# A change to a kernel

A Trainium2 kernel in Tile for eight cores. Each change is traced through the code before it is run; then its result is given, and at the end why.

## The inputs

From the reference program:

~~~python
kernel_name = 'mk_conv_attn_hybrid_d2_conv_nchw256_52d0c3'
~~~

The reference program's inputs, by name, type and shape, before any split over the cores:

~~~text
x: bfloat16 [1, 256, 48, 48]
L0_conv_Wq: bfloat16 [256, 256]
L0_conv_bq: bfloat16 [256]
L0_conv_Wk: bfloat16 [256, 256]
L0_conv_bk: bfloat16 [256]
L0_conv_Wv: bfloat16 [256, 256]
L0_conv_bv: bfloat16 [256]
L0_conv_Wo: bfloat16 [256, 256]
L0_conv_bo: bfloat16 [256]
L1_attn_W0: bfloat16 [256, 256]
L1_attn_b0: bfloat16 [256]
L1_attn_Ws: bfloat16 [256, 64]
L1_attn_bs: bfloat16 [64]
L1_attn_Wqkv: bfloat16 [256, 768]
L1_attn_bqkv: bfloat16 [768]
L1_attn_Wout: bfloat16 [256, 256]
L1_attn_bout: bfloat16 [256]
L1_ffn_Wg: bfloat16 [256, 8]
L1_ffn_bg: bfloat16 [8]
L1_ffn_W1: bfloat16 [8, 256, 1024]
L1_ffn_b1: bfloat16 [8, 1024]
L1_ffn_W2: bfloat16 [8, 1024, 256]
L1_ffn_b2: bfloat16 [8, 256]
~~~

## The kernel

This version passes the check below. Parts that the changes do not touch are left out, as marked.

~~~python
from contextlib import ExitStack
import concourse.bass as bass
import concourse.tile as tile
from concourse import mybir
from concourse.masks import make_identity
ACT = mybir.ActivationFunctionType
ALU = mybir.AluOpType
AX = mybir.AxisListType
F32 = mybir.dt.float32
BF = mybir.dt.bfloat16
I32 = mybir.dt.int32
U32 = mybir.dt.uint32
PSUM = bass.MemoryType.PSUM
GROUPS = [list(range(8))]
NPX = 2304
CAP = 128
LIMIT = 2.0 * (8.0 * 60.0) ** 2 / 1.05
T = 288
NQ = 1152
TT = 96
QT = 9
NSLOT = 81
SH = 256
XCH = ((0, 448, 288), (448, 704, 448), (1152, 704, 448), (1856, 448, 288))
def input_shard_spec():
    return {}
def kernel(tc, ins, outs):
    nc = tc.nc
    X = ins["x"].rearrange("a c h w -> (a c) (h w)")
    OUT = outs[0].rearrange("a c h w -> (a c) (h w)")
    w = {k: ins[k][:] for k in ins}
    def vec(name):
        return w[name].rearrange("(a n) -> a n", a=1)
    with tc.tile_pool(name="const", bufs=1) as cp, tc.tile_pool(name="work", bufs=1) as wk, tc.tile_pool(name="psT", bufs=1, space=PSUM) as pt:
        def pj(shape, dt=F32):
            return pt.tile(shape, dt, name="pj", tag="pj")
        dum = wk.tile([1, 2], F32, name="dum")
        nc.vector.memset(dum[:], 0.0)
        nc.scalar.activation(dum[:, 1:2], dum[:, 0:1], ACT.Exp)
        rows_e = cp.tile([6, 128], BF, name="rows_e")
        nc.scalar.dma_start(out=rows_e[0:2, :], in_=w["L0_conv_bk"].rearrange("(a n) -> a n", n=128))
        nc.scalar.dma_start(out=rows_e[2:6, :].rearrange("p (d n) -> p d n", d=2), in_=w["L0_conv_bq"].rearrange("(a b n) -> a b n", b=1, n=64).broadcast_to([4, 2, 64]))
        bvb = cp.tile([128, 256], BF, name="bvb")
        nc.scalar.dma_start(out=bvb[:], in_=vec("L0_conv_bv").broadcast_to([128, 256]))
        nhalf = cp.tile([128, 3, 1], F32, name="nhalf")
        nc.vector.memset(nhalf[:], -0.5)
        xs = cp.tile([128, 2, NPX], BF, name="xs")
        for off, n, a in XCH:
            nc.sync.dma_start(out=xs[:, :, off:off + n], in_=X[:, off:off + n].rearrange("(k p) n -> p k n", p=128))
        wz = cp.tile([128, 512], BF, name="wz")
        nc.vector.memset(wz[:], 0.0)
        idb = cp.tile([128, 128], BF, name="idb")
        make_identity(nc, idb[:])
        gm = cp.tile([128, 16, 8], F32, name="gm")
# ... lines 55 to 57 left out
        def load2(name, n, eng):
            t = cp.tile([128, 2, n], BF, name="ld_" + name)
            eng.dma_start(out=t[:], in_=w[name].rearrange("(k p) n -> p k n", p=128))
            return t
# ... lines 62 to 65 left out
        gmb = cp.tile([128, 128], F32, name="gmb")
        nc.gpsimd.tensor_scalar_mul(gmb[:], gm[:].rearrange("p a b -> p (a b)"), (NPX - n_act) / NPX)
        pid = nc.sync.partition_id()
        xo = cp.tile([128, 2, T], BF, name="xo")
        nc.sync.dma_start(out=xo[:], in_=X[:, bass.ds(pid * T, T)].rearrange("(k p) n -> p k n", p=128))
        xk = cp.tile([128, 2, SH], BF, name="xk")
        nc.sync.dma_start(out=xk[:], in_=X[:, bass.ds(pid * SH + SH, SH)].rearrange("(k p) n -> p k n", p=128))
        ones = cp.tile([128, 128], BF, name="ones")
        nc.gpsimd.memset(ones[:], 1.0)
        one_r = cp.tile([1, T], BF, name="one_r")
        nc.gpsimd.memset(one_r[:], 1.0)
        kvo = cp.tile([128, 2, 516], BF, name="kvo")
        kva = cp.tile([128, 18, 516], BF, name="kva")
        kvs, kvg = kva[:, 0:2], [kva[:, 2:10], kva[:, 10:18]]
        def vview(t, i):
            return t[:, i, 256:516].rearrange("p (h d) -> p h d", h=4)
# ... lines 82 to 86 left out
        ws_n = load2("L1_attn_Ws", 64, nc.sync)
        wqkv_n = load2("L1_attn_Wqkv", 768, nc.sync)
        wout_n = load2("L1_attn_Wout", 256, nc.sync)
        wg_n = load2("L1_ffn_Wg", 8, nc.sync)
        rows = cp.tile([66, 128], BF, name="rows")
        nc.sync.dma_start(out=rows[0:64, :], in_=w["L1_ffn_b1"].rearrange("e (a n) -> (e a) n", n=128))
        nc.sync.dma_start(out=rows[64:66, :], in_=w["L1_attn_b0"].rearrange("(a n) -> a n", n=128))
        def loadrow(name, n):
            t = cp.tile([1, n], BF, name="row_" + name)
            nc.sync.dma_start(out=t[:], in_=vec(name))
            return t
        bo_r = loadrow("L0_conv_bo", 256)
        bout_r = loadrow("L1_attn_bout", 256)
        bs_r = loadrow("L1_attn_bs", 64)
        bqkv_r = loadrow("L1_attn_bqkv", 768)
        bgb = cp.tile([TT, 8], BF, name="bgb")
        nc.sync.dma_start(out=bgb[:], in_=vec("L1_ffn_bg").broadcast_to([TT, 8]))
        b2n = cp.tile([8, 256], BF, name="b2n")
        nc.sync.dma_start(out=b2n[:], in_=w["L1_ffn_b2"])
        w1 = cp.tile([128, 8, 2, 1024], BF, name="w1")
        w2 = cp.tile([128, 8, 8, 256], BF, name="w2")
        junk = wk.tile([128, 512], BF, name="junk")
        stc = wk.tile([128, 4], F32, name="stc")
        aacc = [wk.tile([128, 2], F32, name="aacc%d" % c) for c in range(len(XCH) - 1)] + [stc[:, 2:4]]
        nblk = sum((n + 511) // 512 for _, n, _ in XCH)
        b0st = wk.tile([128, nblk, 6], F32, name="b0st")
        b1st = wk.tile([128, len(XCH), 6], F32, name="b1st")
        st1 = wk.tile([128, 2], F32, name="st1")
        xn = cp.tile([128, 2, 2 * SH + T], BF, name="xn")
        qd = cp.tile([128, QT, 4, 32], BF, name="qd")
        qdf = qd[:].rearrange("p t h n -> p (t h n)")
        wqT = cp.tile([128, 2, 4, 128], BF, name="wqT")
        wkT = cp.tile([128, 2, 256], BF, name="wkT")
        wvT = cp.tile([128, 2, 256], BF, name="wvT")
        woT = cp.tile([128, 2, 256], BF, name="woT")
        w0T = cp.tile([128, 2, 256], BF, name="w0T")
        cole = cp.tile([128, 6], F32, name="cole")
        cols = cp.tile([128, 64], F32, name="cols")
        b0c = cp.tile([128, 2], BF, name="b0c")
        wsr = cp.tile([128, 2, 64], BF, name="wsr")
        wsf = cp.tile([128, 2, 64], BF, name="wsf")
        wgf = cp.tile([128, 2, 8], BF, name="wgf")
        bws = cp.tile([1, 64], BF, name="bws")
        bwsb = cp.tile([TT, 64], F32, name="bwsb")
        wq2 = cp.tile([128, 2, 768], BF, name="wq2")
        bq2r = cp.tile([1, 768], BF, name="bq2r")
        woutm = cp.tile([128, 2, 4, 256], BF, name="woutm")
        mask4 = cp.tile([128, 4, 64], BF, name="mask4")
        osb = wk.tile([128, QT, 64], BF, name="osb")
        sel0 = cp.tile([8, 128], BF, name="sel0")
        iot = cp.tile([TT, 3, 8], F32, name="iot")
        cap = cp.tile([TT, CAP], BF, name="cap")
        ut = cp.tile([TT, TT], BF, name="ut")
        idw = cp.tile([TT, 3, TT + 8], BF, name="idw")
        idf = cp.tile([128, 128], F32, name="idf")
        engines = {mybir.EngineType.PE, mybir.EngineType.Activation, mybir.EngineType.DVE}
        po_ = tc.tile_pool(name="psO", bufs=1, space=PSUM, side="right")
        po = po_.__enter__()
        with tc.tile_pool(name="psA", bufs=2, space=PSUM) as pa, tc.tile_pool(name="pexp", bufs=7) as pe:
            def big(shape=(128, 2, 512), dt=F32):
                return pa.tile(list(shape), dt, name="s", tag="s")
            def warm(n, ps, rhs):
                for _ in range(n):
                    nc.tensor.matmul(ps[:, 0, 0:rhs.shape[-1]], wz[:, 0:128], rhs, start=True, stop=True)
            def transpose_w(dst, src, eng, ps):
                for co in range(2):
                    for ci in range(2):
                        nc.tensor.transpose(ps[:, ci, co * 128:(co + 1) * 128], src[:, co, ci * 128:(ci + 1) * 128], idb[:])
                eng(dst[:], ps[:])
            def proj_k(ps, off, co):
                for k in range(2):
                    nc.tensor.matmul(ps, wkT[:, k, co * 128:(co + 1) * 128], xn[:, k, off:off + SH], start=k == 0, stop=k == 1)
            def evac_k(dst, ps, co, eng):
                out, in_ = dst[:, :, co * 128:(co + 1) * 128], ps.rearrange("p (a n) -> p a n", a=2)
                if eng is nc.scalar:
                    nc.scalar.activation(out, in_, ACT.Identity, bias=cole[:, co:co + 1])
                else:
                    eng.tensor_scalar_add(out, in_, cole[:, co:co + 1])
            def proj_v(dst, ps, off):
                for i in range(2):
                    for k in range(2):
                        nc.tensor.matmul(ps[:, i * 256:(i + 1) * 256], xn[:, k, off + i * 128:off + (i + 1) * 128], wvT[:, k, :], start=k == 0, stop=k == 1)
                for i in range(2):
                    nc.vector.tensor_tensor(vview(dst, i)[:, :, 0:64], ps[:, i * 256:(i + 1) * 256].rearrange("p (h d) -> p h d", h=4), bvb[:].rearrange("p (h d) -> p h d", h=4), ALU.add)
# ... lines 171 to 185 left out
            def key_tile(i):
                return kva[:, i, :]
            ss = {}
            def ob(b, shape=(128, 512), dt=F32):
                return po.tile(list(shape), dt, name="o%d" % b, tag="o%d" % b)
            with tc.manual_schedule(engines=engines):
# ... lines 192 to 222 left out
                gs = wk.tile([128, 2, 2], F32, name="gs")
                ve = wk.tile([128, 2, 1], F32, name="gve")
                gr = wk.tile([128, 2, 1], F32, name="gr")
# ... lines 226 to 235 left out
                gm_ = wk.tile([128, 2, 1], F32, name="gnm")
# ... lines 237 to 294 left out
            def wo_T():
                wop = wk.tile([128, 2, 256], BF, name="wop")
                for co in range(2):
                    nc.vector.tensor_copy(wop[:, co, :].rearrange("p (m a d) -> p m a d", a=2, m=2), wo_n[:, co, :].rearrange("p (a m d) -> p m a d", a=2, m=2))
                ps = pj([128, 2, 256], BF)
                for co in range(2):
                    for m in range(2):
                        nc.tensor.transpose(ps[:, m, co * 128:(co + 1) * 128], wop[:, co, m * 128:(m + 1) * 128], idb[:])
                nc.vector.tensor_copy(woT[:], ps[:])
            ksq = xs[:].rearrange("p k n -> p (k n)").rearrange("p (i n) -> p i n", n=256)
            qsq = wk.tile([128, NQ], BF, name="qsq")
            halves = cp.tile([128, 2], BF, name="halves")
            flag = wk.tile([1, 1], I32, name="flag")
            nrm = wk.tile([128, 2], F32, name="nrm")
            nps = []
            def squares():
                nc.gpsimd.memset(halves[:], 0.0)
                for r in range(2):
                    nc.gpsimd.memset(halves[r * 64:(r + 1) * 64, r:r + 1], 1.0)
                nc.gpsimd.tensor_tensor(qsq[:], qdf, qdf, ALU.mult)
                nc.gpsimd.tensor_tensor(ksq[:, 0:2], kvs[:, :, 0:256], kvs[:, :, 0:256], ALU.mult)
                for a in range(2):
                    nc.gpsimd.tensor_tensor(ksq[:, 2 + 8 * a:10 + 8 * a], kvg[a][:, :, 0:256], kvg[a][:, :, 0:256], ALU.mult)
            def norms(part):
                if part == 0:
                    nps.append(pj([128, 128]))
                    for t in range(QT):
                        nc.tensor.matmul(nps[0][:, 72 + t:73 + t], qsq[:, t * 128:(t + 1) * 128], ones[:, 0:1], start=True, stop=True)
                for i in range(6 * part, 6 * part + 6):
                    for co in range(2):
                        nc.tensor.matmul(nps[0][:, 4 * i + 2 * co:4 * i + 2 * co + 2], ksq[:, i, co * 128:(co + 1) * 128], halves[:], start=True, stop=True)
                if part == 2:
                    nc.vector.tensor_reduce(nrm[:, 0:1], nps[0][:, 0:72], AX.X, ALU.max)
                    nc.vector.tensor_reduce(nrm[:, 1:2], nps[0][:, 72:81], AX.X, ALU.max)
            def bound():
                ps = pj([1, 2, 128])
                for c in range(2):
                    nc.tensor.matmul(ps[:, c, :], nrm[:, c:c + 1], idf[:], start=True, stop=True)
                m2 = wk.tile([1, 2, 1], F32, name="m2")
                nc.vector.tensor_reduce(m2[:], ps[:], AX.X, ALU.max)
                pr = wk.tile([1, 1], F32, name="pr")
                nc.vector.tensor_tensor(pr[:], m2[:, 0, :], m2[:, 1, :], ALU.mult)
                nc.vector.tensor_single_scalar(flag[:], pr[:], LIMIT, ALU.is_le)
            def fold_s():
                ps = pj([128, 2, 64])
                for c in range(2):
                    for k in range(2):
                        nc.tensor.matmul(ps[:, c, :], w0T[:, k, c * 128:(c + 1) * 128], ws_n[:, k, :], start=k == 0, stop=k == 1)
                nc.vector.tensor_copy(wsr[:], ps[:])
            def center(dst, src, n):
                ps = pj([128, 1, n])
                for k in range(2):
                    nc.tensor.matmul(ps[:, 0, :], ones[:], src[:, k, :], start=k == 0, stop=k == 1)
                nc.vector.scalar_tensor_tensor(dst[:], ps[:].broadcast_to([128, 2, n]), -1.0 / 256, src[:], ALU.mult, ALU.add)
            def fold_bs():
                ps = pj([1, 64])
                for k in range(2):
                    nc.tensor.matmul(ps[:], b0c[:, k:k + 1], ws_n[:, k, :], start=k == 0, stop=k == 1)
                nc.vector.tensor_tensor(bws[:], ps[:], bs_r[:], ALU.add)
                ps = pj([TT, 64])
                nc.tensor.matmul(ps[:], ones[0:1, 0:TT], bws[:], start=True, stop=True)
                nc.vector.tensor_copy(bwsb[:], ps[:])
            def fold_qkv(c, m):
                ps = pj([128, 384])
                for k in range(2):
                    nc.tensor.matmul(ps[:], w0T[:, k, c * 128:(c + 1) * 128], wqkv_n[:, k, m * 384:(m + 1) * 384], start=k == 0, stop=k == 1)
                nc.vector.tensor_copy(wq2[:, c, m * 384:(m + 1) * 384], ps[:])
            def fold_bq(m):
                ps = pj([1, 384])
                for k in range(2):
                    nc.tensor.matmul(ps[:], b0c[:, k:k + 1], wqkv_n[:, k, m * 384:(m + 1) * 384], start=k == 0, stop=k == 1)
                nc.vector.tensor_tensor(bq2r[:, m * 384:(m + 1) * 384], ps[:], bqkv_r[:, m * 384:(m + 1) * 384], ALU.add)
            def late_cols():
                ps = pj([128, 66], BF)
                nc.tensor.transpose(ps[:], rows[:], idb[:66, :66])
                nc.vector.tensor_copy(cols[:], ps[:, 0:64])
                nc.vector.tensor_copy(b0c[:], ps[:, 64:66])
            def late_const():
                make_identity(nc, idf[:])
                nc.gpsimd.memset(mask4[:], 1.0)
                nc.gpsimd.affine_select(out=mask4[:], in_=mask4[:], compare_op=ALU.is_ge, fill=0.0, base=0, pattern=[[-32, 4], [0, 64]], channel_multiplier=1)
                nc.gpsimd.affine_select(out=mask4[:], in_=mask4[:], compare_op=ALU.is_ge, fill=0.0, base=31, pattern=[[32, 4], [0, 64]], channel_multiplier=-1)
                nc.gpsimd.memset(woutm[:], 0.0)
                for b in range(4):
                    r = slice(b * 32, b * 32 + 32)
                    nc.gpsimd.tensor_copy(woutm[r, :, b, :], wout_n[r, :, :])
                nc.gpsimd.memset(sel0[:], 0.0)
                nc.gpsimd.memset(sel0[0:1, :], 1.0)
                iot_i = cp.tile([TT, 8], I32, name="iot_i")
                nc.gpsimd.iota(iot_i[:], pattern=[[1, 8]], base=0, channel_multiplier=0)
                for i in range(3):
                    nc.gpsimd.tensor_copy(iot[:, i, :], iot_i[:])
                cap_i = cp.tile([TT, CAP], I32, name="cap_i")
                nc.gpsimd.iota(cap_i[:], pattern=[[1, CAP]], base=1, channel_multiplier=0)
                nc.gpsimd.tensor_copy(cap[:], cap_i[:])
                nc.gpsimd.memset(ut[:], 1.0)
                nc.gpsimd.affine_select(out=ut[:], in_=ut[:], compare_op=ALU.is_gt, fill=0.0, base=0, pattern=[[1, TT]], channel_multiplier=-1)
                for i in range(3):
                    nc.gpsimd.tensor_copy(idw[:, i, 0:TT], idb[0:TT, 0:TT])
            work[14] = [squares]
            for t in range(3):
                work[66 + t] = [lambda t=t: norms(t)]
            work[70] = [bound]
            late = [late_cols, late_const, wo_T, lambda: transpose_w(w0T, w0_n, nc.vector.tensor_copy, pj([128, 2, 256], BF)), fold_s, lambda: center(wsf, wsr, 64), fold_bs, lambda: center(wgf, wg_n, 8)]
            late += [lambda c=c, m=m: fold_qkv(c, m) for c in range(2) for m in range(2)] + [lambda: fold_bq(0), lambda: fold_bq(1)]
            for i, f in enumerate(late):
                work.setdefault(12 + 4 * i, []).append(f)
            with tc.manual_schedule(engines=engines):
                for n in range(NSLOT):
                    p = pe.tile([128, 2, 512], BF, name="p")
# ... lines 405 to 411 left out
            with tc.If(safe < 1):
                mx = wk.tile([128, QT, 1], F32, name="gmx")
                mt = wk.tile([128, QT, 1], F32, name="gmt")
                nc.vector.memset(mx[:], -3.0e38)
                kc = wk.tile([128, 1, 256], BF, name="kc")
# ... lines 417 to 425 left out
                nm = wk.tile([128, 2, 64], BF, name="nm")
# ... lines 427 to 431 left out
                nmt = wk.tile([128, 1, 128], BF, name="nmt")
                nc.vector.tensor_copy(nmt[:, 0, :], ps[:])
                pick = wk.tile([128, QT, 128], BF, name="pick")
# ... lines 435 to 441 left out
                kh = wk.tile([128, 1, 128], BF, name="kh")
                vh = wk.tile([128, 1, 130], BF, name="vh")
                with tc.For_i(0, 18, 1) as t:
                    with tc.For_i(0, 2, 1) as co:
                        nc.vector.tensor_copy(kh[:], kva[:, bass.ds(t, 1), bass.ds(co * 128, 128)])
                        nc.vector.tensor_copy(vh[:], kva[:, bass.ds(t, 1), bass.ds(co * 130 + 256, 130)])
                        for c in (0, 4, 8):
# ... lines 449 to 455 left out
                            p = pe.tile([128, 2, 512], BF, name="p")
# ... lines 457 to 462 left out
        with tc.tile_pool(name="psU", bufs=1, space=PSUM) as pu, tc.tile_pool(name="ffn", bufs=2) as fp, ExitStack() as late_pools:
            tk = [pu.tile([128, 512], F32, name="tk%d" % i, tag="tk%d" % i) for i in range(2)]
            accs = [pj([128, 512]), pu.tile([128, 512], F32, name="pu", tag="pu")]
            turns = {"m": 0, "h": 0}
            def pm(shape, dt=F32):
                return pb.tile(shape, dt, name="m", tag="m")
            def ph(shape, dt=F32):
                turns["p"] = turns.get("p", 0) + 1
                return (pu, pb)[turns["p"] % 2].tile(shape, dt, name="hp", tag="hp", bufs=1)
            def warm2(n, ps=None):
                if ps is None:
                    ps = ph([128, 256])[:]
                for _ in range(n):
                    nc.tensor.matmul(ps, wz[:, 0:128], wz[:, 0:256], start=True, stop=True)
            def ti(i):
                return tk[i // 2][0:TT, (i % 2) * 256:(i % 2) * 256 + 256]
            def tok(i):
                return slice(i * TT, (i + 1) * TT)
            def add_t(i, lhsT, rhs, stop=False):
                nc.tensor.matmul(ti(i), lhsT, rhs, start=False, stop=stop, skip_group_check=True)
            def add_c(c, lhsT, rhs, start=False):
                nc.tensor.matmul(accs[c][:, 0:T], lhsT, rhs, start=start, stop=False, skip_group_check=True)
            def stats(st, mv, r, split=False):
                def fin(i):
                    if split and i == 2:
                        nc.vector.tensor_tensor(r[:, i, :], mv[:, i, 0:1], mv[:, i, 0:1], ALU.mult)
                        nc.vector.scalar_tensor_tensor(r[:, i, :], mv[:, i, 1:2], 1e-5, r[:, i, :], ALU.add, ALU.subtract)
                    else:
                        nc.vector.bn_aggr(mv[:, i, :], st[:, i, :])
                        nc.vector.tensor_scalar_add(r[:, i, :], mv[:, i, 1:2], 1e-5)
                    nc.gpsimd.tensor_tensor(r[:, i, :], r[:, i, :], nhalf[0:TT, i, :], ALU.pow)
# ... lines 494 to 502 left out
                fin(2)
            def turn(dst, src, eng, i, pool):
                ps = pool([128, 2, TT], BF)
                for k in range(2):
                    nc.tensor.transpose(ps[:, k, :], src[:, i, k * 128:(k + 1) * 128], idb[:TT, :TT])
                return lambda: eng(dst[:, :, tok(i)], ps[:])
            vcopy, scopy = nc.vector.tensor_copy, nc.scalar.copy
            with tc.manual_schedule(engines=engines):
                for i in range(3):
                    for k in range(2):
                        nc.tensor.matmul(ti(i)[:, k * 128:(k + 1) * 128], xo[:, k, tok(i)], idb[:], start=(i % 2 == 0 and k == 0), stop=False, skip_group_check=True)
                    add_t(i, ones[0:1, 0:TT], bo_r[:])
                rd = wk.tile([128, QT, 1], F32, name="rd")
                os_ = wk.tile([128, 7, 65], F32, name="os")
# ... lines 517 to 519 left out
                nc.vector.tensor_tensor(os_[:].rearrange(f), o[0][:, 0:455], os_[:].rearrange(f), ALU.add)
                nc.vector.reciprocal(rd[:, 0:7], os_[:, :, 64:65])
                nc.vector.reciprocal(rd[:, 7:9], o2[:, :, 64:65])
                nc.vector.tensor_tensor(osb[:, 0:7], os_[:, :, 0:64], rd[:, 0:7].broadcast_to([128, 7, 64]), ALU.mult)
                nc.vector.tensor_tensor(osb[:, 7:9], o2[:, :, 0:64], rd[:, 7:9].broadcast_to([128, 2, 64]), ALU.mult)
            po_.__exit__(None, None, None)
            pb = late_pools.enter_context(tc.tile_pool(name="psB", bufs=2, space=PSUM, side="right"))
            with tc.manual_schedule(engines=engines):
                oT = wk.tile([128, 2, QT, 32], BF, name="oT")
                for i in range(3):
                    ps = (pm, pm, ph)[i]([128, 3, 2, 32])
                    for t in range(3):
                        for a in range(2):
                            nc.tensor.matmul(ps[a * 64:(a + 1) * 64, t].rearrange("p m n -> p (m n)"), osb[:, 3 * i + t, :], idb[:, a * 64:(a + 1) * 64], start=True, stop=True)
                    (vcopy, scopy, vcopy)[i](oT[:, :, 3 * i:3 * i + 3, :].rearrange("p m t n -> p t m n"), ps[:])
                for c in range(2):
                    add_c(c, idb[:], xo[:, c, :], start=True)
                    add_c(c, bo_r[:, c * 128:(c + 1) * 128], one_r[:])
                for i in range(3):
                    for k in range(2):
                        add_t(i, oT[:, k, 3 * i:3 * i + 3, :].rearrange("p t n -> p (t n)"), woT[:, k, :])
                for c in range(2):
                    for k in range(2):
                        add_c(c, woT[:, k, c * 128:(c + 1) * 128], oT[:, k].rearrange("p t n -> p (t n)"))
                st1_ = wk.tile([TT, 3, 6], F32, name="ln1s")
                mv1 = wk.tile([TT, 3, 2], F32, name="ln1m")
                r1 = wk.tile([TT, 3, 1], F32, name="ln1r")
                stats(st1_, mv1, r1)
                x1 = wk.tile([TT, 3, 256], BF, name="x1")
                tT = wk.tile([128, 2, T], BF, name="tT")
                sl = wk.tile([TT, 3, 64], F32, name="sl")
                mx = wk.tile([TT, 3, 1], F32, name="mx")
                se = wk.tile([TT, 3, 64], BF, name="se")
                sm = wk.tile([TT, 3, 1], F32, name="sm")
                smr = wk.tile([TT, 3, 1], F32, name="smr")
                sw = wk.tile([TT, 3, 64], BF, name="sw")
                swr = wk.tile([TT, 3, 64], BF, name="swr")
# ... lines 557 to 565 left out
                for i in range(3):
                    nc.vector.scalar_tensor_tensor(sl[:, i, :], ps[:, i, :], r1[:, i, :], bwsb[:], ALU.mult, ALU.add)
                    nc.vector.tensor_reduce(mx[:, i, :], sl[:, i, :], AX.X, ALU.max, negate=True)
                    nc.scalar.activation(se[:, i, :], sl[:, i, :], ACT.Exp, bias=mx[:, i, :], accum_out=sm[:, i, :])
                for i in range(3):
                    add_t(i, ones[0:1, 0:TT], bout_r[:])
                for c in range(2):
                    add_c(c, bout_r[:, c * 128:(c + 1) * 128], one_r[:])
                warm2(8)
                zp = pm([128, 3, 64])
                for i in range(3):
# ... lines 577 to 580 left out
                    for c in (2, 0, 1):
                        lhsT = ones[0:TT, :] if c == 2 else x1[:, i, c * 128:(c + 1) * 128]
                        nc.tensor.matmul(zp[:, c, :], lhsT, (sw if c == 2 else swr)[:, i, :], start=i == 0 and c == 2, stop=i == 2 and c == 1, skip_group_check=True)
                    warm2(2)
                zs = wk.tile([128, 192], BF, name="zs")
                vcopy(zs[:], zp[:].rearrange("p a b -> p (a b)"))
                zall = wk.tile([128, 8, 192], BF, name="zall")
                with tc.collective(replica_groups=GROUPS, shared_outs=[zall[:]], sems=1) as cc:
# ... lines 589 to 591 left out
                swT = wk.tile([64, T], BF, name="swT")
# ... lines 593 to 602 left out
                den = wk.tile([128, 64], F32, name="den")
                nc.vector.tensor_scalar_add(den[:], dsum[:], 1e-9)
                zb = wk.tile([128, 2, 64], BF, name="zb")
                scopy(zb[:], zsum[:])
                db = wk.tile([1, 64], BF, name="db")
                scopy(db[:], dsum[0:1, :])
                rden = wk.tile([128, 1, 64], F32, name="rden")
                nc.vector.reciprocal(rden[:, 0, :], den[:])
                mr = wk.tile([128, 4, 64], F32, name="mr")
                nc.vector.tensor_tensor(mr[:], mask4[:], rden[:].broadcast_to([128, 4, 64]), ALU.mult)
                warm2(2)
                def qkv(j, pool):
                    ps = pool([128, 2, 64])
                    for n in range(2):
                        m = slice((2 * j + n) * 128, (2 * j + n + 1) * 128)
                        for k in range(2):
                            nc.tensor.matmul(ps[:, n, :], wq2[:, k, m], zb[:, k, :], start=k == 0, stop=False)
                        nc.tensor.matmul(ps[:, n, :], bq2r[:, m], db[:], start=False, stop=True)
                    return ps
                qps_, kps, vps = qkv(0, ph), qkv(1, pm), qkv(2, pm)
                kT2 = wk.tile([128, 2, 64], BF, name="kT2")
                qm = wk.tile([128, 2, 4, 64], BF, name="qm")
# ... lines 625 to 632 left out
                vT = wk.tile([128, 2, 64], BF, name="vT")
                nc.vector.tensor_tensor(vT[:], vps[:], rden[:].broadcast_to([128, 2, 64]), ALU.mult)
                vw = wk.tile([128, 2, 2, 256], BF, name="vw")
# ... lines 636 to 642 left out
                smx = wk.tile([128, 4, 1], F32, name="smx")
                nc.vector.tensor_reduce(smx[:], sc[:], AX.X, ALU.max)
                sd = wk.tile([128, 4, 64], F32, name="sd")
# ... lines 646 to 650 left out
                sz = wk.tile([128, 4, 1], F32, name="sz")
                nc.vector.tensor_reduce(sz[:], sd[:], AX.X, ALU.add)
                nc.vector.reciprocal(sz[:], sz[:])
                sa = wk.tile([128, 4, 64], BF, name="sa")
                nc.vector.tensor_tensor(sa[:], sd[:], sz[:].broadcast_to([128, 4, 64]), ALU.mult)
                warm2(10)
                aT = wk.tile([128, 2, 128], BF, name="aT")
# ... lines 658 to 663 left out
                for g in range(2):
                    for n in range(2):
                        nc.tensor.matmul(mp[:], aT[:, g, n * 64:(n + 1) * 64], vw[:, g, n, :], start=g == 0 and n == 0, stop=g == 1 and n == 1)
                ms = wk.tile([64, 256], BF, name="ms")
                vcopy(ms[:], mp[:])
                warm2(3)
                for i in range(3):
                    add_t(i, swT[:, tok(i)], ms[:], stop=i > 0)
                for c in range(2):
                    add_c(c, ms[:, c * 128:(c + 1) * 128], swT[:])
                st2_ = wk.tile([TT, 3, 6], F32, name="ln2s")
                mv2 = wk.tile([TT, 3, 2], F32, name="ln2m")
                r2 = wk.tile([TT, 3, 1], F32, name="ln2r")
# ... lines 677 to 685 left out
                x2 = wk.tile([TT, 3, 256], BF, name="x2")
                x2T = wk.tile([128, 2, T], BF, name="x2T")
                nmr = wk.tile([TT, 1], F32, name="nmr")
# ... lines 689 to 701 left out
                lgs = wk.tile([TT, 3, 8], F32, name="lgs")
                t8 = wk.tile([TT, 3, 8], F32, name="t8")
                i8 = wk.tile([TT, 3, 8], U32, name="i8")
# ... lines 705 to 710 left out
                i8f = wk.tile([TT, 3, 2], F32, name="i8f")
                vcopy(i8f[:], i8[:, :, 0:2])
                m12 = wk.tile([TT, 2, 3, 8], F32, name="m12")
                for c in range(2):
                    nc.vector.tensor_tensor(m12[:, c], iot[:], i8f[:, :, c:c + 1].broadcast_to([TT, 3, 8]), ALU.is_equal)
                mask = wk.tile([TT, 3, 8], BF, name="mask")
                nc.vector.tensor_tensor(mask[:], m12[:, 0], m12[:, 1], ALU.add)
                dlt = wk.tile([TT, 3, 1], F32, name="dlt")
                nc.vector.tensor_tensor(dlt[:], t8[:, :, 0:1], t8[:, :, 1:2], ALU.subtract)
                dm = wk.tile([TT, 3, 8], F32, name="dm")
                nc.vector.tensor_tensor(dm[:], m12[:, 0], m12[:, 1], ALU.subtract)
                up0 = {}
                def dense_up(t):
                    hp = cyc_h([128, T])
                    for k in range(2):
                        nc.tensor.matmul(hp[:], w1[:, 0, k, t * 128:(t + 1) * 128], x2T[:, k, :], start=k == 0, stop=k == 1)
                    up0[t] = fp.tile([128, T], BF, name="hf", bufs=8)
                    nc.scalar.activation(up0[t][:], hp[:], ACT.Gelu, bias=cols[:, t:t + 1])
                def cyc(tag, spare):
                    def f(shape, dt=F32):
                        turns[tag] += 1
                        if turns[tag] % 3 == 0:
                            return pu.tile(shape, dt, name=spare, tag=spare)
                        return (pm if tag == "m" else ph)(shape, dt)
                    return f
# ... lines 736 to 746 left out
                s1 = wk.tile([TT, 3, 8], F32, name="s1")
                rkc = wk.tile([1, 7], F32, name="rkc")
# ... lines 749 to 751 left out
                cm = wk.tile([1, 1], F32, name="cm")
                fits = wk.tile([1, 1], I32, name="fits")
                def perm(s1e, shift=0.0, eng=nc.gpsimd):
                    pt_ = fp.tile([TT, 3, CAP], BF, name="perm", bufs=3)
                    for i in range(3):
                        if shift:
                            eng.tensor_scalar(pt_[:, i, :], cap[:], s1e[:, i, :], -shift, ALU.subtract, ALU.is_equal)
                        else:
                            eng.tensor_scalar(pt_[:, i, :], cap[:], s1e[:, i, :], None, ALU.is_equal)
                    return pt_
                def pick_in(pt_, eng):
                    ps = cyc_m([128, 2, CAP])
                    for k in range(2):
                        for i in range(3):
                            nc.tensor.matmul(ps[:, k, :], x2[:, i, k * 128:(k + 1) * 128], pt_[:, i, :], start=i == 0, stop=i == 2)
                    xg = fp.tile([128, 2, CAP], BF, name="xg")
                    return xg, lambda: eng(xg[:], ps[:])
                def spread_out(pt_, wcol):
                    ps = cyc_m([128, 3, TT + 8])
                    for i in range(3):
                        nc.tensor.matmul(ps[:, i, :], pt_[:, i, :], idw[:, i, :], start=True, stop=True)
                    g = fp.tile([128, 1], F32, name="g")
                    nc.vector.tensor_reduce(g[:], ps[:, :, TT + wcol], AX.X, ALU.add)
                    pw = fp.tile([128, 3, TT], BF, name="pw")
                    nc.vector.tensor_scalar(pw[:], ps[:, :, 0:TT], g[:], None, ALU.mult)
                    return pw
                def expert_up(xg, w1e, bcol):
                    hs = fp.tile([128, 8, CAP], BF, name="hs")
                    for t in range(8):
                        hp = cyc_h([128, CAP])
                        for k in range(2):
                            nc.tensor.matmul(hp[:], w1e[:, k, t * 128:(t + 1) * 128], xg[:, k, :], start=k == 0, stop=k == 1)
                        nc.scalar.activation(hs[:, t, :], hp[:], ACT.Gelu, bias=bcol[:, t:t + 1])
                    return hs
                def expert_down(hs, pw, w2e, last=False):
                    ps = cyc_m([128, 256])
                    for t in range(8):
                        nc.tensor.matmul(ps[:], hs[:, t, :], w2e[:, t, :], start=t == 0, stop=t == 7)
                    y = fp.tile([128, 256], BF, name="y")
                    if last:
                        vcopy(y[:, 0:128], ps[:, 0:128])
                        vcopy(y[:, 128:256], ps[:, 128:256])
                    else:
                        vcopy(y[:], ps[:])
                    for c in range(2):
                        add_c(c, y[:, c * 128:(c + 1) * 128], pw[:].rearrange("p i n -> p (i n)"))
# ... lines 798 to 801 left out
                g1 = wk.tile([TT, 3, 1], F32, name="g1")
# ... lines 803 to 808 left out
                wdT = wk.tile([8, T], BF, name="wdT")
# ... lines 810 to 814 left out
                wb = wk.tile([128, T], BF, name="wb")
                vcopy(wb[:], ps[:])
                ev()
                nc.vector.tensor_reduce(cm[:], rkc[:], AX.X, ALU.max)
                nc.vector.tensor_single_scalar(fits[:], cm[:], float(CAP), ALU.is_le)
                xgs, pws = {1: xg1}, {}
                for t in range(6, 8):
                    dense_up(t)
                hws = []
                for t in range(8):
                    hw = fp.tile([128, T], BF, name="hw", bufs=8)
                    (nc.vector if t < 6 else nc.gpsimd).tensor_tensor(hw[:], up0[t][:], wb[:], ALU.mult)
                    hws.append(hw)
                hss = {1: expert_up(xgs[1], w1[:, 1], cols[:, 8:16])}
                for c in range(2):
                    add_c(c, b2n[:, c * 128:(c + 1) * 128], wdT[:])
                for t in range(8):
                    for c in range(2):
                        add_c(c, w2[:, 0, t, c * 128:(c + 1) * 128], hws[t][:])
            for e in range(1, 8):
                if e < 7:
                    xgs[e + 1], ev = pick_in(perms[e + 1], scopy if e % 2 else vcopy)
                    ev()
                if e < 6:
                    perms[e + 2] = perm(s1[:, :, e + 2:e + 3])
                pws[e] = spread_out(perms[e], e)
                if e < 7:
                    hss[e + 1] = expert_up(xgs[e + 1], w1[:, e + 1], cols[:, 8 * e + 8:8 * e + 16])
                expert_down(hss[e], pws[e], w2[:, e], e == 7)
            fit = nc.values_load(fits[0:1, 0:1], min_val=0, max_val=1)
            with tc.If(fit < 1):
                kf = kva[:].rearrange("p i n -> p (i n)")
                w1e = kf[:, 0:2048].rearrange("p (a k n) -> p a k n", a=1, k=2)
                w2e = kf[:, 2048:4096].rearrange("p (a t n) -> p a t n", a=1, t=8)
                s1e = wk.tile([TT, 3, 1], F32, name="s1e")
                b1e = wk.tile([128, 1, 8], F32, name="b1e")
# ... lines 851 to 861 left out
            fo = wk.tile([128, 2, T], BF, name="fo")
# ... lines 863 to 872 left out
~~~

## The check

Each version is built for the chip and then run in the instruction-level simulator with its race detector on. The run must end, and the outputs must be finite and agree with the reference within bounds. A version can fail by a data race, a semaphore race, a deadlock, NaN or inf, wrong values, a read of memory that it has not written, or a refusal by the build. The simulator fills memory that was never written with NaN and refuses most reads of bytes that still belong to an earlier tile. Tile gives a tile its slot at its first write; tiles of one tag take their slots in the order in which the code first writes them, while other ready work may be reordered; a deadlock over slots is found when the kernel is built.

## Change 1, to the kernel above

~~~diff
--- before.py
+++ after.py
@@ -72,8 +72,6 @@
         nc.sync.dma_start(out=xk[:], in_=X[:, bass.ds(pid * SH + SH, SH)].rearrange("(k p) n -> p k n", p=128))
         ones = cp.tile([128, 128], BF, name="ones")
         nc.gpsimd.memset(ones[:], 1.0)
-        one_r = cp.tile([1, T], BF, name="one_r")
-        nc.gpsimd.memset(one_r[:], 1.0)
         kvo = cp.tile([128, 2, 516], BF, name="kvo")
         kva = cp.tile([128, 18, 516], BF, name="kva")
         kvs, kvg = kva[:, 0:2], [kva[:, 2:10], kva[:, 10:18]]
@@ -88,15 +86,20 @@
         wqkv_n = load2("L1_attn_Wqkv", 768, nc.sync)
         wout_n = load2("L1_attn_Wout", 256, nc.sync)
         wg_n = load2("L1_ffn_Wg", 8, nc.sync)
-        rows = cp.tile([66, 128], BF, name="rows")
+        rows = cp.tile([68, 128], BF, name="rows")
         nc.sync.dma_start(out=rows[0:64, :], in_=w["L1_ffn_b1"].rearrange("e (a n) -> (e a) n", n=128))
         nc.sync.dma_start(out=rows[64:66, :], in_=w["L1_attn_b0"].rearrange("(a n) -> a n", n=128))
+        nc.sync.dma_start(out=rows[66:68, :], in_=w["L0_conv_bo"].rearrange("(a n) -> a n", n=128))
         def loadrow(name, n):
             t = cp.tile([1, n], BF, name="row_" + name)
             nc.sync.dma_start(out=t[:], in_=vec(name))
             return t
-        bo_r = loadrow("L0_conv_bo", 256)
-        bout_r = loadrow("L1_attn_bout", 256)
+        bob = cp.tile([TT, 256], BF, name="bob")
+        nc.sync.dma_start(out=bob[:], in_=vec("L0_conv_bo").broadcast_to([TT, 256]))
+        boutb = cp.tile([64, 256], BF, name="boutb")
+        nc.sync.dma_start(out=boutb[:], in_=vec("L1_attn_bout").broadcast_to([64, 256]))
+        xt = cp.tile([TT, 3, 256], F32, name="xt")
+        xob = cp.tile([128, 2, T], F32, name="xob")
         bs_r = loadrow("L1_attn_bs", 64)
         bqkv_r = loadrow("L1_attn_bqkv", 768)
         bgb = cp.tile([TT, 8], BF, name="bgb")
@@ -123,6 +126,7 @@
         cole = cp.tile([128, 6], F32, name="cole")
         cols = cp.tile([128, 64], F32, name="cols")
         b0c = cp.tile([128, 2], BF, name="b0c")
+        boc = cp.tile([128, 2], F32, name="boc")
         wsr = cp.tile([128, 2, 64], BF, name="wsr")
         wsf = cp.tile([128, 2, 64], BF, name="wsf")
         wgf = cp.tile([128, 2, 8], BF, name="wgf")
@@ -365,10 +369,20 @@
                     nc.tensor.matmul(ps[:], b0c[:, k:k + 1], wqkv_n[:, k, m * 384:(m + 1) * 384], start=k == 0, stop=k == 1)
                 nc.vector.tensor_tensor(bq2r[:, m * 384:(m + 1) * 384], ps[:], bqkv_r[:, m * 384:(m + 1) * 384], ALU.add)
             def late_cols():
-                ps = pj([128, 66], BF)
-                nc.tensor.transpose(ps[:], rows[:], idb[:66, :66])
+                ps = pj([128, 68], BF)
+                nc.tensor.transpose(ps[:], rows[:], idb[:68, :68])
                 nc.vector.tensor_copy(cols[:], ps[:, 0:64])
                 nc.vector.tensor_copy(b0c[:], ps[:, 64:66])
+                nc.vector.tensor_copy(boc[:], ps[:, 66:68])
+                for c in range(2):
+                    nc.gpsimd.tensor_scalar(xob[:, c, :], xo[:, c, :], boc[:, c:c + 1], None, ALU.add)
+            def residual():
+                ps = pj([TT, 3, 256], BF)
+                for i in range(3):
+                    for k in range(2):
+                        nc.tensor.transpose(ps[:, i, k * 128:(k + 1) * 128], xo[:, k, i * TT:(i + 1) * TT], idb[:])
+                for i in range(3):
+                    nc.vector.tensor_tensor(xt[:, i, :], ps[:, i, :], bob[:], ALU.add)
             def late_const():
                 make_identity(nc, idf[:])
                 nc.gpsimd.memset(mask4[:], 1.0)
@@ -393,10 +407,10 @@
                     nc.gpsimd.tensor_copy(idw[:, i, 0:TT], idb[0:TT, 0:TT])
             work[14] = [squares]
             for t in range(3):
-                work[66 + t] = [lambda t=t: norms(t)]
-            work[70] = [bound]
+                work[70 + t] = [lambda t=t: norms(t)]
+            work[74] = [bound]
             late = [late_cols, late_const, wo_T, lambda: transpose_w(w0T, w0_n, nc.vector.tensor_copy, pj([128, 2, 256], BF)), fold_s, lambda: center(wsf, wsr, 64), fold_bs, lambda: center(wgf, wg_n, 8)]
-            late += [lambda c=c, m=m: fold_qkv(c, m) for c in range(2) for m in range(2)] + [lambda: fold_bq(0), lambda: fold_bq(1)]
+            late += [lambda c=c, m=m: fold_qkv(c, m) for c in range(2) for m in range(2)] + [lambda: fold_bq(0), lambda: fold_bq(1), residual]
             for i, f in enumerate(late):
                 work.setdefault(12 + 4 * i, []).append(f)
             with tc.manual_schedule(engines=engines):
@@ -508,15 +522,16 @@
                 return lambda: eng(dst[:, :, tok(i)], ps[:])
             vcopy, scopy = nc.vector.tensor_copy, nc.scalar.copy
             with tc.manual_schedule(engines=engines):
-                for i in range(3):
-                    for k in range(2):
-                        nc.tensor.matmul(ti(i)[:, k * 128:(k + 1) * 128], xo[:, k, tok(i)], idb[:], start=(i % 2 == 0 and k == 0), stop=False, skip_group_check=True)
-                    add_t(i, ones[0:1, 0:TT], bo_r[:])
+                vcopy(tk[0][0:TT, :], xt[:, 0:2, :].rearrange("p a b -> p (a b)"))
+                vcopy(ti(2), xt[:, 2, :])
+                vcopy(accs[0][:, 0:T], xob[:, 0, :])
+                warm2(9, pu.tile([128, 256], F32, name="hp", tag="hp", bufs=1)[:])
                 rd = wk.tile([128, QT, 1], F32, name="rd")
                 os_ = wk.tile([128, 7, 65], F32, name="os")
                 f = "p a b -> p (a b)"
                 o2 = o[2][:, 0:130].rearrange("p (j d) -> p j d", d=65)
                 nc.scalar.copy(os_[:].rearrange(f), o[1][:, 0:455])
+                scopy(accs[1][:, 0:T], xob[:, 1, :])
                 nc.vector.tensor_tensor(os_[:].rearrange(f), o[0][:, 0:455], os_[:].rearrange(f), ALU.add)
                 nc.vector.reciprocal(rd[:, 0:7], os_[:, :, 64:65])
                 nc.vector.reciprocal(rd[:, 7:9], o2[:, :, 64:65])
@@ -532,9 +547,6 @@
                         for a in range(2):
                             nc.tensor.matmul(ps[a * 64:(a + 1) * 64, t].rearrange("p m n -> p (m n)"), osb[:, 3 * i + t, :], idb[:, a * 64:(a + 1) * 64], start=True, stop=True)
                     (vcopy, scopy, vcopy)[i](oT[:, :, 3 * i:3 * i + 3, :].rearrange("p m t n -> p t m n"), ps[:])
-                for c in range(2):
-                    add_c(c, idb[:], xo[:, c, :], start=True)
-                    add_c(c, bo_r[:, c * 128:(c + 1) * 128], one_r[:])
                 for i in range(3):
                     for k in range(2):
                         add_t(i, oT[:, k, 3 * i:3 * i + 3, :].rearrange("p t n -> p (t n)"), woT[:, k, :])
@@ -567,10 +579,6 @@
                     nc.vector.scalar_tensor_tensor(sl[:, i, :], ps[:, i, :], r1[:, i, :], bwsb[:], ALU.mult, ALU.add)
                     nc.vector.tensor_reduce(mx[:, i, :], sl[:, i, :], AX.X, ALU.max, negate=True)
                     nc.scalar.activation(se[:, i, :], sl[:, i, :], ACT.Exp, bias=mx[:, i, :], accum_out=sm[:, i, :])
-                for i in range(3):
-                    add_t(i, ones[0:1, 0:TT], bout_r[:])
-                for c in range(2):
-                    add_c(c, bout_r[:, c * 128:(c + 1) * 128], one_r[:])
                 warm2(8)
                 zp = pm([128, 3, 64])
                 for i in range(3):
@@ -581,7 +589,8 @@
                     for c in (2, 0, 1):
                         lhsT = ones[0:TT, :] if c == 2 else x1[:, i, c * 128:(c + 1) * 128]
                         nc.tensor.matmul(zp[:, c, :], lhsT, (sw if c == 2 else swr)[:, i, :], start=i == 0 and c == 2, stop=i == 2 and c == 1, skip_group_check=True)
-                    warm2(2)
+                    if i < 2:
+                        warm2(1)
                 zs = wk.tile([128, 192], BF, name="zs")
                 vcopy(zs[:], zp[:].rearrange("p a b -> p (a b)"))
                 zall = wk.tile([128, 8, 192], BF, name="zall")
@@ -665,7 +674,7 @@
                     for n in range(2):
                         nc.tensor.matmul(mp[:], aT[:, g, n * 64:(n + 1) * 64], vw[:, g, n, :], start=g == 0 and n == 0, stop=g == 1 and n == 1)
                 ms = wk.tile([64, 256], BF, name="ms")
-                vcopy(ms[:], mp[:])
+                nc.vector.tensor_tensor(ms[:], mp[:], boutb[:], ALU.add)
                 warm2(3)
                 for i in range(3):
                     add_t(i, swT[:, tok(i)], ms[:], stop=i > 0)
@@ -752,7 +761,7 @@
                 cm = wk.tile([1, 1], F32, name="cm")
                 fits = wk.tile([1, 1], I32, name="fits")
                 def perm(s1e, shift=0.0, eng=nc.gpsimd):
-                    pt_ = fp.tile([TT, 3, CAP], BF, name="perm", bufs=3)
+                    pt_ = fp.tile([TT, 3, CAP], BF, name="perm", bufs=4)
                     for i in range(3):
                         if shift:
                             eng.tensor_scalar(pt_[:, i, :], cap[:], s1e[:, i, :], -shift, ALU.subtract, ALU.is_equal)
@@ -815,32 +824,67 @@
                 wb = wk.tile([128, T], BF, name="wb")
                 vcopy(wb[:], ps[:])
                 ev()
-                nc.vector.tensor_reduce(cm[:], rkc[:], AX.X, ALU.max)
-                nc.vector.tensor_single_scalar(fits[:], cm[:], float(CAP), ALU.is_le)
                 xgs, pws = {1: xg1}, {}
                 for t in range(6, 8):
                     dense_up(t)
                 hws = []
                 for t in range(8):
                     hw = fp.tile([128, T], BF, name="hw", bufs=8)
-                    (nc.vector if t < 6 else nc.gpsimd).tensor_tensor(hw[:], up0[t][:], wb[:], ALU.mult)
+                    nc.vector.tensor_tensor(hw[:], up0[t][:], wb[:], ALU.mult)
                     hws.append(hw)
-                hss = {1: expert_up(xgs[1], w1[:, 1], cols[:, 8:16])}
+                nc.vector.tensor_reduce(cm[:], rkc[:], AX.X, ALU.max)
+                nc.vector.tensor_single_scalar(fits[:], cm[:], float(CAP), ALU.is_le)
+                hss, ys, dps = {}, {}, {}
+                def up(e, t):
+                    if t == 0:
+                        hss[e] = fp.tile([128, 8, CAP], BF, name="hs", bufs=3)
+                    hp = cyc_h([128, CAP])
+                    for k in range(2):
+                        nc.tensor.matmul(hp[:], w1[:, e, k, t * 128:(t + 1) * 128], xgs[e][:, k, :], start=k == 0, stop=k == 1)
+                    nc.scalar.activation(hss[e][:, t, :], hp[:], ACT.Gelu, bias=cols[:, 8 * e + t:8 * e + t + 1])
+                def down(e, ts):
+                    for t in ts:
+                        if t == 0:
+                            dps[e] = cyc_m([128, 256])
+                        nc.tensor.matmul(dps[e][:], hss[e][:, t, :], w2[:, e, t, :], start=t == 0, stop=t == 7)
+                    if 7 in ts:
+                        ys[e] = fp.tile([128, 256], BF, name="y")
+                        if e < 7:
+                            vcopy(ys[e][:], dps[e][:])
+                        else:
+                            vcopy(ys[e][:, 0:128], dps[e][:, 0:128])
+                            vcopy(ys[e][:, 128:256], dps[e][:, 128:256])
+                def out(e):
+                    for c in range(2):
+                        add_c(c, ys[e][:, c * 128:(c + 1) * 128], pws[e][:].rearrange("p i n -> p (i n)"))
+                def pick(e, eng):
+                    xgs[e], ev = pick_in(perms[e], eng)
+                    ev()
+                pick(2, vcopy)
+                up(1, 0)
+                up(1, 1)
                 for c in range(2):
                     add_c(c, b2n[:, c * 128:(c + 1) * 128], wdT[:])
                 for t in range(8):
                     for c in range(2):
                         add_c(c, w2[:, 0, t, c * 128:(c + 1) * 128], hws[t][:])
-            for e in range(1, 8):
-                if e < 7:
-                    xgs[e + 1], ev = pick_in(perms[e + 1], scopy if e % 2 else vcopy)
-                    ev()
-                if e < 6:
-                    perms[e + 2] = perm(s1[:, :, e + 2:e + 3])
-                pws[e] = spread_out(perms[e], e)
-                if e < 7:
-                    hss[e + 1] = expert_up(xgs[e + 1], w1[:, e + 1], cols[:, 8 * e + 8:8 * e + 16])
-                expert_down(hss[e], pws[e], w2[:, e], e == 7)
+                    if t < 6:
+                        up(1, t + 2)
+                pws[1] = spread_out(perms[1], 1)
+                for e in range(3, 8):
+                    perms[e] = perm(s1[:, :, e:e + 1])
+                for e in range(1, 8):
+                    fill = [lambda: down(e, (0, 1)), lambda: e > 1 and out(e - 1), lambda: down(e, (2, 3)), lambda: down(e, (4, 5)), lambda: down(e, (6, 7))]
+                    for t in range(8):
+                        if e < 7:
+                            up(e + 1, t)
+                        if t < 5:
+                            fill[t]()
+                        elif t == 5 and e < 6:
+                            pick(e + 2, vcopy if e % 2 else scopy)
+                        elif t == 6 and e < 7:
+                            pws[e + 1] = spread_out(perms[e + 1], e + 1)
+                out(7)
             fit = nc.values_load(fits[0:1, 0:1], min_val=0, max_val=1)
             with tc.If(fit < 1):
                 kf = kva[:].rearrange("p i n -> p (i n)")
~~~

### Trace

1. Hunks in order.
- `one_r` is removed.
- `rows` grows to 68 partitions, with `L0_conv_bo` in rows 66:68.
- `bo_r` and `bout_r` give way to `bob` [96,256] and `boutb` [64,256]; `xt` and `xob` (F32) and `boc` are new.
- `late_cols` transposes 68 rows, fills `boc`, and GpSimd fills `xob`.
- `residual` fills `xt` through a `pj` tile.
- norms move to slots 70–72, bound to 74, and residual is appended to `late`.
- The start matmuls of `tk` and `accs` become `vcopy`/`scopy` into PSUM; warm2(9) goes on `hp`.
- The `add_c` pair with `start=True` is removed.
- The `bout_r` adds are removed, and `boutb` is folded into `ms`.
- `perm` goes to bufs=4, `hs` to bufs=3; the expert loop is re-ordered into up/down/out/pick.

2. Are the new SBUF operands written before they are read? `rows[66:68]` comes by DMA, and `idb[:68,:68]` fits the 68-row input. `boc` is copied from `ps[:, 66:68]` in `late_cols`, then read by GpSimd from SBUF, which is legal; `xo` comes by its own DMA. `bob` and `boutb` come by DMA under those names. Tile derives the semaphores from these accesses.

3. `residual`: the output is `ps[:, i, k*128:...]`, 96 partitions by 128, bf16 in and out. The tile holds 3*256*2 = 1536 bytes, within one 2 KiB bank. DVE reads one PSUM input and writes `xt` in SBUF. `late` now has 15 entries, so residual has i=14 and slot 12+56 = 68. Norms hold `nps[0]` from 70 to 72 and bound runs at 74, so `pj` (bufs=1) has no crossing lifetimes: residual's last read is emitted before the first norms matmul. No slot cycle arises here.

4. What do the new PSUM copies leave behind? The lines are `vcopy(tk[0][0:TT, :], ...)`, `vcopy(ti(2), ...)`, `vcopy(accs[0][:, 0:T], xob[:, 0, :])` and `scopy(accs[1][:, 0:T], ...)`. All are F32 writes by DVE or ACT, which is legal. The following `add_t` and `add_c` use `start=False`. The PSUM page of the Trainium skill says VectorE and ScalarE writes neither set nor clear the written bits, and that a matmul without `first_mm` adds where the bit is set and overwrites where it is clear. Correctness therefore turns on the bits each bank inherits.

5. `tk0`, `tk1`, `pu` and `hp` are four banks. The pool psA held two slots of [128,2,512] F32, which is also four banks; psO has three and psT one, making eight. When the arm `with tc.If(safe < 1):` does not run, the last matmuls in psA are the scores of slots 79 and 80, whose lines are left out. If each bank received one 512-column matmul, all its bits are set, and the copies would be added to. A chunk count supports this: 81*4 = 324 chunks of 128 per bank half, nine per (key tile, co). Slot 79 covers 316–319 and slot 80 covers 320–323, both inside the last group 315–323. Whether each is one matmul is not shown, so these three accumulators stay undecided, though plausible.

6. `accs[0]` is different: `accs = [pj([128, 512]), ...]`, the single psT bank. Its printed history ends with residual (68), norms (70–72) and bound (74). In norms every matmul has `start=True`, and each clears the whole 2 KiB bank over the quadrants it writes. Part 0 writes columns 72..80, then i=0..5; part 1 i=6..11; part 2 i=12..17. The final one is i=17, co=1, writing columns 4*17+2 = 70 and 71 on 128 partitions. After it only columns 70 and 71 have bits set, in all four quadrants.

7. Bound then writes `ps[:, c, :]` with one output partition, so only quadrant 0 is touched. c=0 clears that quadrant's bank and sets columns 0–127; c=1 clears again and sets 128–255. Afterwards quadrant 0 has bits on 128–255 only, and quadrants 1–3 on columns 70 and 71 only.

8. Does anything printed set the bits between bound and the first `add_c`? `warm2(9, pu.tile(... tag="hp"))` goes to the psU bank, not psT. The other warm2 calls use `ph`, in pu or pb. Lines 405–411 and 517–519 are left out; no printed line there takes `pj`. The `late` list ends at 68 and `work` at 74. The removed `add_c(c, idb[:], xo[:, c, :], start=True)` was what cleared and set this bank.

9. The first `add_c` on `accs[0]` is now `add_c(c, woT[:, k, ...], oT[:, k]...)` with c=0, k=0, over columns 0–287. In quadrants 1–3 the bits are clear on 286 of the 288 columns, so the product overwrites `xob[:, 0, :]` and sets the bits. In quadrant 0, columns 0–127 and 256–287 are overwritten. k=1 and all later matmuls then add properly. x + bo is lost for nearly all of channels 0–127 in this accumulator. The result is finite, and nothing raises an error.

10. Could the simulator clear only the addressed columns, leaving old bits set? The kept `zp` code starts only at `i == 0 and c == 2` and lets c=0 and c=1 follow without start in a reused `m` bank. The removed `ti` code likewise started only its first 128 columns. Both need whole-bank clearing to come out right, so the simulator's bits follow that rule.

11. The bout fold: `ms` gains `boutb` on every one of 64 rows, and `swT` distributes `ms` per token. If the weights sum to one, each token receives bout once, up to bf16 rounding. The forming of `swT` is left out.

12. Expert loop: perms 1 and 2 are live, 3 and 4 take fresh slots, 5 follows perm 1's readers (`spread_out(perms[1], 1)` precedes it), and 6 waits for `spread_out(2)` at e=1, t=6. Only GpSimd waits there. perm 7 waits for perm 3 at e=2, and the readers need no later perm first.

13. `xg` (bufs 2): pick(e+2) at t=5 takes xg[e]'s slot, whose ups are over, while xg[e+1] remains for t=6 and 7. `hs` with three slots holds e and e+1. `pw`: spread_out(e+1) at t=6 follows out(e-1) at t=1. `dps[e]` is evacuated at t=4 before the next `cyc_m` use at t=5. No cycle appears.

14. Weighing: the lost bits in the psT bank follow from printed lines on every schedule, since bound and norms keep their order on `pj`. Nothing found earlier stops the build or races. The forecast is finite but wrong outputs, because half of the channels lack the residual; the remaining doubt is an unseen matmul on the `pj` bank.

Verdict before the run: it gives wrong values (chance of passing: 10 in 100).

### Result

The version was refused by the build.

~~~text
AssertionError: In a pool, same tags must have the same bufs, align_bytes and offset, but bufs 2 != 3 or align_bytes 32 != 32 or offset None != None for hs
~~~

## Trying a fix

The message compares two requests for the tag `hs` in pool `fp`: 2 is the pool default, used in `expert_up`; 3 is `bufs=3` in the new `up`. The align values, 32 and 32, agree. The new loop needs no `expert_up`, so its remaining caller is likely the left-out overflow arm. `expert_up` must also ask for 3; lowering `up` to 2 would undo the change. `perm`, `xg`, `y` and `hp` show no such disagreement. Steps 6 to 9 hold and name a second fault behind the refusal: bound and norms leave most written bits of the `accs[0]` bank clear, so the first `add_c` overwrites `xob`. Each seeded bank needs its bits set before the copies. One full-width zero matmul per bank does that, also for `tk` and `accs[1]`, whose inherited bits rest on left-out lines.

~~~diff
--- before.py
+++ after.py
@@ -523,4 +523,6 @@
             vcopy, scopy = nc.vector.tensor_copy, nc.scalar.copy
             with tc.manual_schedule(engines=engines):
+                for b in tk + accs:
+                    nc.tensor.matmul(b[:], wz[:, 0:128], wz[:], start=True, stop=True)
                 vcopy(tk[0][0:TT, :], xt[:, 0:2, :].rearrange("p a b -> p (a b)"))
                 vcopy(ti(2), xt[:, 2, :])
@@ -786,5 +788,5 @@
                     return pw
                 def expert_up(xg, w1e, bcol):
-                    hs = fp.tile([128, 8, CAP], BF, name="hs")
+                    hs = fp.tile([128, 8, CAP], BF, name="hs", bufs=3)
                     for t in range(8):
                         hp = cyc_h([128, CAP])
~~~

Both `hs` requests now say 3. The four zero matmuls write 512 columns on 128 partitions, so every bit is set; the copies wait for them and keep the bits, and later `start=False` matmuls add. They add no tile and no bank. The refusal may still hide another fault: the third `hs` and fourth `perm` buffers cost space, and the re-ordered expert loop and the fold of `boutb` through `swT` rest partly on left-out lines. A pass is more likely than not. Chance of passing: 70 in 100.

The patched version passed the check.

The pass confirms that equal counts for `hs` end the refusal. It does not test the zero matmuls alone, and the patched version was not run on a chip. The patch cures, and adds four matmuls. "lowering `up` to 2 would undo the change" is false: `up(e + 2, 0)` follows `down(e, (6, 7))`, so two slots suffice there too. Since the edit to `expert_up` ended the refusal, that helper is still called, but the call lies in left-out lines and its place is a guess. The inherited bits of `tk` and `accs[1]` also rest on left-out lines.

## Why change 1 failed

In one pool, every allocation of one tag must ask for the same number of buffers, and for the same `align_bytes` and offset; the rule comes from the build's assertion. A site that names no count takes the pool's. Before the change `expert_up` was the only printed site of `hs`, so nothing could disagree with it. The build refused the version, so there is no program to reach a chip.

The trace in hindsight. Step 13 went wrong: "`hs` with three slots holds e and e+1". It took the new count as settled for the tag and never compared it with the unchanged allocation in `expert_up`. Step 1 had noted "`hs` to bufs=3" as if one site had been edited, though `up` adds a site and `expert_up` stays defined. The kept `w1e` and `b1e` pointed to a likely remaining user. `perm` differs: its new `bufs=4` stands in the single printed helper that allocates it. Step 14's "Nothing found earlier stops the build" fell with step 13, and its forecast of finite but wrong outputs named the wrong kind of failure.

The overwritten accumulator in steps 6 to 9 was never run by itself. Its recount holds for the printed code: after `bound`, bits stand on columns 128–255 in quadrant 0 and on 70 and 71 elsewhere. Step 8 passed over the arm `with tc.If(safe < 1):`, whose left-out lines could put a matmul on the `pj` bank when that arm runs. The patched version does not have that fault, because its `start=True` matmuls with `wz` set the bits before the copies.

To carry over. When a change adds or alters `bufs=` on a tile, find every other allocation with that name or tag in the same pool, including helpers that lost their visible callers, and compare the counts with the pool's default.
